# A change to a kernel

A Trainium2 kernel in raw Bass. Each change is traced through the code before it is run; then its result is given, and at the end why.

## The inputs

The reference program's inputs, by name, type and shape:

~~~text
x: float32 [128, 64, 128]
ctx_1024: float32 [128, 64, 128]
mask_BxSxS2_bf1: bool [128, 64, 64]
g_xattn: float32 [4]
g_ffn: float32 [4]
L0_xattn_Wq: float32 [128, 1024]
L0_xattn_Wk: float32 [128, 1024]
L0_xattn_Wv: float32 [128, 1024]
L0_xattn_Wo: float32 [1024, 128]
L0_ffn_W_sw: float32 [128, 8]
L0_ffn_b_sw: float32 [8]
L0_ffn_W1: float32 [8, 128, 512]
L0_ffn_b1: float32 [8, 512]
L0_ffn_W2: float32 [8, 512, 128]
L0_ffn_b2: float32 [8, 128]
L1_xattn_wq: float32 [128, 128]
L1_xattn_bq: float32 [128]
L1_xattn_wk: float32 [128, 128]
L1_xattn_bk: float32 [128]
L1_xattn_wv: float32 [128, 128]
L1_xattn_bv: float32 [128]
L1_xattn_wo: float32 [128, 128]
L1_xattn_bo: float32 [128]
L1_ffn_w1: float32 [512, 128]
L1_ffn_b1: float32 [512]
L1_ffn_w2: float32 [128, 512]
L1_ffn_b2: float32 [128]
L2_xattn_Wq: float32 [128, 128]
L2_xattn_bq: float32 [128]
L2_xattn_Wk: float32 [128, 128]
L2_xattn_bk: float32 [128]
L2_xattn_Wv: float32 [128, 128]
L2_xattn_bv: float32 [128]
L2_xattn_Wo: float32 [128, 128]
L2_xattn_bo: float32 [128]
L2_ffn_router_kernel_DE: float32 [128, 8]
L2_ffn_kernel_gating_EDF: float32 [8, 128, 256]
L2_ffn_kernel_up_EDF: float32 [8, 128, 256]
L2_ffn_kernel_down_EFD: float32 [8, 256, 128]
L3_xattn_Wq: float32 [128, 128]
L3_xattn_bq: float32 [128]
L3_xattn_Wk: float32 [128, 128]
L3_xattn_bk: float32 [128]
L3_xattn_Wv: float32 [128, 128]
L3_xattn_bv: float32 [128]
L3_xattn_Wo: float32 [128, 128]
L3_xattn_bo: float32 [128]
L3_ffn_Wg: float32 [128, 8]
L3_ffn_W1: float32 [8, 128, 512]
L3_ffn_b1: float32 [8, 512]
L3_ffn_W2: float32 [8, 512, 128]
L3_ffn_b2: float32 [8, 128]
~~~

## The kernel

This version passes the check below. Parts that the changes do not touch are left out, as marked.

~~~python
from contextlib import ExitStack
import numpy as np
import concourse.bass as bass
from concourse import mybir
P = 128
ALU = mybir.AluOpType
ACT = mybir.ActivationFunctionType
F32 = mybir.dt.float32
BF16 = mybir.dt.bfloat16
U8 = mybir.dt.uint8
I32 = mybir.dt.int32
U32 = mybir.dt.uint32
AX = mybir.AxisListType
BATCH, SEQ, D = 128, 64, 128
# ... lines 15 to 19 left out
FF = 512
# ... lines 21 to 54 left out
    def par(self, s, buffers=2):
        return (self.t - s) % buffers
# ... lines 57 to 90 left out
    def sb(self, name, shape, dt=F32):
        return self.ctx.enter_context(self.nc.sbuf_tensor(f"{self.name}_{name}", shape, dt))
# ... lines 93 to 101 left out
        ph = Phase(nc, ctx, "setup")
# ... lines 103 to 122 left out
class Head:
    def __init__(self, ph, g, rows, ks, own):
        self.g, self.rows, self.ks, self.own = g, rows, ks, own
        self.got = ph.sb("got", [P, 2, ks, 2, D])
        self.term = ph.sb("term", [P, 2, 2, D])
        self.arrived = [ph.sem(f"arrived{k}") for k in range(2)]
        self.terms_done, self.partly, self.combined = ph.sems("terms_done partly combined")
    def gather(self, nc, pool, t, s, ready, count):
        g = self.g
        for k in range(self.ks):
            for tile in range(2):
                col = t.item(s) * 2 + tile
                pool.wait_ge(ready, count)
                wait(pool, self.terms_done, t.done(s + 2))
                pool.indirect_dma_start(self.got[:, t.par(s), k, tile, :], None, self.rows,
                                        bass.IndirectOffsetOnAxis(ap=g.get[k][:, col:col + 1], axis=0),
                                        bounds_check=self.rows.shape[0] - 1, oob_is_err=False).then_inc(self.arrived[t.par(s)], 16)
    def combine(self, nc, pool, t, s, ready, count):
        g, par, n = self.g, t.par(s), t.done(s)
        tiles = slice(t.item(s) * 2, t.item(s) * 2 + 2)
# ... lines 143 to 147 left out
        for k in range(2):
            last = nc.gpsimd.tensor_tensor(self.term[:, k, :, :], others[k], g.weight[k][:, tiles].unsqueeze(2).broadcast_to([P, 2, D]),
# ... lines 150 to 153 left out
        nc.gpsimd.tensor_tensor(self.term[:, 0, :, :], self.term[:, 0, :, :], self.term[:, 1, :, :], ALU.add).then_inc(self.partly, 1)
        pool.wait_ge(ready, count)
        wait(pool, self.partly, n)
        nc.gpsimd.tensor_tensor(xs, xs, self.term[:, 0, :, :], ALU.add).then_inc(self.combined, 1)
class Router:
# ... lines 159 to 171 left out
        self.chosen, self.before, self.of_batch = ph.sb("chosen", wide, BF16), ph.sb("before", [P, EXPERTS], BF16), ph.sb("of_batch", [P, EXPERTS])
# ... lines 173 to 182 left out
        self.ph, self.steps = ph, {}
# ... lines 184 to 207 left out
        g, par, k = self.g, t.par(s), self.tiles
# ... lines 209 to 235 left out
    def count(self, nc, pe, t, s, bank):
# ... lines 237 to 242 left out
        return nc.tensor.matmul(bank[:, 0:n], ones, self.before[:, :].unsqueeze(1).broadcast_to([P, BATCH_TILES, EXPERTS]),
# ... lines 244 to 262 left out
    def dve(self, nc, dve, t, s, updated, n_updated, read, n_read):
        g, k, V = self.g, self.tiles, nc.vector
# ... lines 265 to 270 left out
        def over(a):
            return a.unsqueeze(1).broadcast_to([P, BATCH_TILES, EXPERTS])
        def over_experts(a):
            return a.unsqueeze(2).broadcast_to([P, BATCH_TILES, EXPERTS])
# ... lines 275 to 337 left out
        if t.live(s + 1):
            dve.wait_ge(self.w_in, self.loads)
            wait(dve, self.rstd_done, n1)
            for tile in range(k):
                last = V.tensor_scalar(
                    g.xn[:, t.item(s + 1) * k + tile, :], g.x[:, t.item(s + 1) * k + tile, :],
                    self.mv[:, t.par(s + 1), tile, 0:1], self.rstd[:, t.par(s + 1), tile:tile + 1], ALU.subtract, ALU.mult)
            last.then_inc(self.xn_done, 1)
    def chain(self, count, name):
        at = [0]
        def link():
            at[0] += 1
            key = (name, at[0])
            if key not in self.steps:
                self.steps[key] = self.ph.sem(f"{name}{at[0]}")
            return self.steps[key], count
        return link
def beats(t, first, n):
    return max(0, min(t - first + 1, n))
def attention_split(nc, g, name, gate_col, wq, bq, wk, bk, wv, bv, wo, bo, kind, mask=None, head=None, router=None):
    ITEMS = TILES // 2
    SCALE = float(1.0 / np.sqrt(np.float32(8)))
    HIDE = float(2.0 ** 100)
    folded, stable = kind == "masked", kind == "stable"
    STAT, NORM, TURN, PROJ = 1, 2, 3, 4
    SCORE, PROB, OUT, STREAM = (5, 6, 7, 8) if stable else (5, 7, 8, 9)
    SLOTS_QK, SLOTS_CTX = 4, 8
    LAST = STREAM + 1
    with ExitStack() as ctx:
        ph = Phase(nc, ctx, name)
        head = head and Head(ph, g, *head)
        tail = router and Router(ph, g, *router, 2)
        wq_s, wk_s, wv_s = ph.sb("wq", [P, D]), ph.sb("wk", [P, D]), ph.sb("wv", [P, D])
        wo_s = ph.sb("wo", [P, 2, D]) if folded else ph.sb("wo", [P, D])
        bq_s, bk_s, bq_scaled = ph.sb("bq", [P, 1]), ph.sb("bk", [P, 1]), ph.sb("bq_scaled", [P, 1])
        bk_masked = ph.sb("bk_masked", [P, 4])
        bv_s, bv_three, bo_s = ph.sb("bv", [P, 1]), ph.sb("bv_three", [P, 3]), ph.sb("bo", [1, D])
        bias, bias_rest = ph.sb("bias", [3, 2, D]), ph.sb("bias_rest", [3, 2, D])
        bias_part, bias_rows = ph.sb("bias_part", [3, 3, 2, D], BF16), ph.sb("bias_rows", [3, 2, D], BF16)
        minus_ones = ph.sb("minus_ones", [P, 64], BF16)
        ctx_t = ph.sb("ctx_t", [P, SLOTS_CTX, 256])
        st, mv = ph.sb("st", [P, 2, 2, 6]), ph.sb("mv", [P, 2, 2, 2])
        var_eps, rstd = ph.sb("var_eps", [P, 2, 2]), ph.sb("rstd", [P, 2, 2])
        xn, xn_t = ph.sb("xn", [P, 2, 2, D]), ph.sb("xn_t", [P, 2, 256])
# ... lines 382 to 388 stand in the diff
            top, rest = ph.sb("top", [P, 4, 8]), ph.sb("top_rest", [P, 4, 8])
            split, top_d = ph.sb("split", [P, 4, 4, 8], BF16), ph.sb("top_d", [P, 2, 8, P], BF16)
        recip, ctx_out = ph.sb("recip", [P, 2, 16]), ph.sb("ctx_out", [P, 2, 2, D])
        ctx_out_t = None if folded else ph.sb("ctx_out_t", [P, 2, 2, 2, 64])
        if mask is not None:
            mask_raw = ph.sb("mask_raw", [P, 2, TILES, 64], U8)
            hide = ph.sb("hide", [P, 2, TILES, 64], BF16)
        X, Z = ph.ps("X", [P, 4, 512]), ph.ps("Z", [P, 4, 512])
        QK = X[:, 0, :] if stable else Z[:, 0, :]
        XV = Z[:, 1, :]
        TOP, RANKS, TURNED = X[:, 0, 0:P], X[:, 3 if stable else 0, 256:384], X[:, 3 if folded else 2, :]
        WO = X[:, 1:3, 0:P] if folded else X[:, 1, 0:256].rearrange("p (t d) -> p t d", t=2)
        (weights_in, cleared, widened, bias_filled, bias_copied, bias_chained, ready, hidden, stats_part, stats_done, eps_done, rstd_done, xn_done, xv_filled, xv_drained, qk_filled, q_ready, qk_drained,
         s_filled, top_done, hi_done, rest_done, mid_done, split_done, top_filled, diag_done, p_filled, relu_done, plus_done, log_done, prob_done,
         o_filled, recip_done, o_drained, turned_filled, turned_drained, wo_filled, wo_drained, ranks_filled, ranks_drained) = ph.sems(
            "weights_in cleared widened bias_filled bias_copied bias_chained ready hidden stats_part stats_done eps_done rstd_done xn_done xv_filled xv_drained qk_filled q_ready qk_drained "
            "s_filled top_done hi_done rest_done mid_done split_done top_filled diag_done p_filled relu_done plus_done log_done prob_done "
            "o_filled recip_done o_drained turned_filled turned_drained wo_filled wo_drained ranks_filled ranks_drained")
        ctx_in = [ph.sem(f"ctx_in{k}") for k in range(SLOTS_CTX)]
        q_masked = [ph.sem(f"q_masked{k}") for k in range(SLOTS_QK)]
        block = ctx.enter_context(nc.Block())
        ident = g.const[:, C_IDENT:C_IDENT + P]
        ones_bf = g.const_bf[0:3, C_ONES:C_ONES + P]
        LOADED = 16 * (8 + 3 * folded)
        T0 = LAST
        DEPTH = LAST + 6 if tail else LAST
        XV_BEATS, TURNED_FROM = ITEMS + PROB - TURN, T0 + 2 if folded else OUT
        TURNED_BEATS = (ITEMS + (T0 + 2 if tail else OUT)) - TURNED_FROM
        RANKS_BEATS = ITEMS + 1
        def turns(t):
            return (not folded and t.live(OUT)) or (tail and t.live(T0 + 2))
        def ranks(t):
            return tail and (t.live(T0 + 3) or tail.batch(t, T0 + 4))
        def reused(t, s, slots):
            return 16 * ((t.t - s) // slots + 1) if t.t >= s else 0
        @block.sync
        def _(sp):
            sp.dma_start(wq_s[:, :], wq).then_inc(weights_in, 16)
            sp.dma_start(wk_s[:, :], wk).then_inc(weights_in, 16)
            sp.dma_start(wv_s[:, :], wv).then_inc(weights_in, 16)
            sp.dma_start(bq_s[:, :], bq).then_inc(weights_in, 16)
            sp.dma_start(bk_s[:, :], bk).then_inc(weights_in, 16)
            if folded:
                sp.dma_start(bias[:, 0, :], bv.partition_broadcast(3)).then_inc(weights_in, 16)
                sp.dma_start(bias[:, 1, :], bo.partition_broadcast(3)).then_inc(weights_in, 16)
# ... lines 434 to 436 left out
                    sp.dma_start(mask_raw[:, h, :, :], mask[h]).then_inc(weights_in, 16)
            else:
                sp.dma_start(bv_s[:, :], bv.unsqueeze(1)).then_inc(weights_in, 16)
                sp.dma_start(bo_s[:, :], bo.unsqueeze(0)).then_inc(weights_in, 16)
                sp.dma_start(wo_s[:, :], wo).then_inc(weights_in, 16)
            if tail:
                tail.load(sp)
            sp.wait_ge(cleared, 1)
            def step(t):
                if t.live(2):
                    wait(sp, xv_filled, beats(t.t - 10 + PROB, TURN, XV_BEATS) if t.t >= 10 else 0)
                    slot = t.par(2, SLOTS_CTX)
                    sp.dma_start(ctx_t[:, slot, :], g.ctx_t[:, t.item(2) * 256:t.item(2) * 256 + 256]).then_inc(ctx_in[slot], 16)
                if t.live(PROJ):
                    slot, before = t.par(PROJ, SLOTS_QK), PROJ + SLOTS_QK
                    wait(sp, qk_drained if stable else q_ready, t.done(PROJ))
                    wait(sp, p_filled, t.done(before))
                    for j in range(4):
                        sp.dma_start(q_m[j:P:4, slot, j, :], q_t[j:P:4, slot, :]).then_inc(q_masked[slot], 16)
            for t in range(2, ITEMS + PROJ):
                step(Step(sp, ITEMS, t))
        @block.gpsimd
        def _(pool):
            nc.gpsimd.memset(q_m[:, :, :, :], 0.0).then_inc(cleared, 1)
            if folded:
                pool.wait_ge(weights_in, LOADED)
                nc.gpsimd.tensor_scalar(hide[:, 1, :, :], mask_raw[:, 1, :, :], HIDE, -HIDE, ALU.mult, ALU.add).then_inc(hidden, 1)
            def step(t):
                if t.live(NORM):
                    pool.wait_ge(ready, 1)
                    wait(pool, stats_done, t.done(NORM))
                    nc.gpsimd.tensor_tensor(var_eps[:, t.par(NORM), :], mv[:, t.par(NORM), :, 1], g.eps[:, 0:2], ALU.add).then_inc(eps_done, 1)
                    pool.wait_ge(ready, 1)
                    wait(pool, eps_done, t.done(NORM))
                    nc.gpsimd.tensor_tensor(rstd[:, t.par(NORM), :], var_eps[:, t.par(NORM), :], g.neg_half[:, 0:2],
                                            ALU.pow).then_inc(rstd_done, 1)
                if head and t.live(1):
                    head.combine(nc, pool, t, 1, ready, 1)
                if head and t.live(0):
                    head.gather(nc, pool, t, 0, ready, 1)
                if tail:
                    tail.pool(nc, pool, t, T0)
            pipeline(pool, ITEMS, T0 + tail.depth() if tail else NORM + 1, step)
            if tail:
                tail.finish(pool, ITEMS)
# ... lines 482 to 488 stand in the diff
            dve.wait_ge(weights_in, LOADED)
            V.tensor_scalar(bq_scaled[:, :], bq_s[:, :], SCALE, None, ALU.mult)
            V.tensor_tensor(bk_masked[:, :], g.const[:, C_JMASK:C_JMASK + 4], bk_s[:, :].broadcast_to([P, 4]), ALU.mult)
            if not folded:
                V.tensor_copy(bv_three[:, :], bv_s[:, :].broadcast_to([P, 3])).then_inc(widened, 1)
                dve.wait_ge(bias_filled, 1)
                V.memset(bias[:, 0, :], 0.0)
                V.tensor_copy(bias[:, 1, :], X[0:3, 1, 0:D]).then_inc(bias_copied, 1)
                dve.wait_ge(bias_copied, 1)
            V.tensor_copy(bias_part[:, 0, :, :], bias[:, :, :]).then_inc(bias_chained, 1)
            dve.wait_ge(bias_chained, 1)
            V.tensor_tensor(bias_rest[:, :, :], bias[:, :, :], bias_part[:, 0, :, :], ALU.subtract).then_inc(bias_chained, 1)
            dve.wait_ge(bias_chained, 2)
            V.tensor_copy(bias_part[:, 1, :, :], bias_rest[:, :, :]).then_inc(bias_chained, 1)
            dve.wait_ge(bias_chained, 3)
            V.tensor_tensor(bias_part[:, 2, :, :], bias_rest[:, :, :], bias_part[:, 1, :, :], ALU.subtract).then_inc(bias_chained, 1)
            dve.wait_ge(bias_chained, 4)
            V.tensor_scalar(bias[:, :, :], bias_part[:, 0, :, :], g.const[0:3, C_IDENT:C_IDENT + 1], None, ALU.mult).then_inc(bias_chained, 1)
            dve.wait_ge(bias_chained, 5)
            V.scalar_tensor_tensor(bias_rest[:, :, :], bias_part[:, 1, :, :], g.const[0:3, C_IDENT + 1:C_IDENT + 2], bias[:, :, :],
                                   ALU.mult, ALU.add).then_inc(bias_chained, 1)
            dve.wait_ge(bias_chained, 6)
            V.scalar_tensor_tensor(bias_rows[:, :, :], bias_part[:, 2, :, :], g.const[0:3, C_IDENT + 2:C_IDENT + 3], bias_rest[:, :, :],
                                   ALU.mult, ALU.add).then_inc(ready, 1)
            if folded:
                V.tensor_scalar(hide[:, 0, :, :], mask_raw[:, 0, :, :], HIDE, -HIDE, ALU.mult, ALU.add).then_inc(hidden, 1)
            if tail:
                tail.prepare(nc, dve)
            def normalise(t):
                dve.wait_ge(ready, 1)
                wait(dve, rstd_done, t.done(NORM))
                wait(dve, xv_filled, beats(t.t - 1, TURN, XV_BEATS))
                for tile in range(2):
                    last = V.tensor_scalar(xn[:, t.par(NORM), tile, :], g.x[:, t.item(NORM) * 2 + tile, :],
                                           mv[:, t.par(NORM), tile, 0:1], rstd[:, t.par(NORM), tile:tile + 1], ALU.subtract, ALU.mult)
                last.then_inc(xn_done, 1)
            def step(t):
                n = t.done(SCORE)
                if t.live(SCORE) and not stable:
                    dve.wait_ge(ready, 1)
                    wait(dve, s_filled, n)
                    V.tensor_reduce(top[:, :, :].rearrange("p r a -> p (r a)"), X[:, :, :].rearrange("p r (a k) -> p (r a) k", k=64),
                                    AX.X, ALU.max).then_inc(top_done, 1)
                    dve.wait_ge(ready, 1)
                    wait(dve, top_done, n)
                    wait(dve, top_filled, t.done(SCORE + 1))
                    V.tensor_copy(split[:, :, 0, :], top[:, :, :]).then_inc(hi_done, 1)
                    dve.wait_ge(ready, 1)
                    wait(dve, hi_done, n)
                    V.tensor_tensor(rest[:, :, :], top[:, :, :], split[:, :, 0, :], ALU.subtract).then_inc(rest_done, 1)
                    dve.wait_ge(ready, 1)
                    wait(dve, rest_done, n)
                    V.tensor_copy(split[:, :, 1, :], rest[:, :, :]).then_inc(mid_done, 1)
                    dve.wait_ge(ready, 1)
                    wait(dve, mid_done, n)
                    V.tensor_tensor(split[:, :, 2, :], rest[:, :, :], split[:, :, 1, :], ALU.subtract).then_inc(split_done, 1)
                if t.live(PROB) and stable:
                    for r in range(4):
                        dve.wait_ge(ready, 1)
                        wait(dve, relu_done, 4 * t.done(PROB) - 3 + r)
# ... lines 549 to 555 stand in the diff
                    dve.wait_ge(ready, 1)
                    wait(dve, recip_done, t.done(OUT))
                    if folded:
                        wait(dve, wo_filled, t.done(OUT + 2))
                    else:
                        wait(dve, turned_filled, beats(t.t - 2, TURNED_FROM, TURNED_BEATS))
                    for b in range(2):
                        last = V.tensor_tensor(ctx_out[:, t.par(OUT), b, :].rearrange("p (h c) -> p h c", c=8), o[:, b, :, 0:8],
                                               recip[:, b, :].unsqueeze(2).broadcast_to([P, 16, 8]), ALU.mult)
                    last.then_inc(o_drained, 1)
                if t.live(SCORE) and not stable:
                    dve.wait_ge(ready, 1)
                    wait(dve, top_filled, n)
                    wait(dve, p_filled, t.done(SCORE + 2))
                    V.tensor_tensor(top_d[:, t.par(SCORE), :, :], TOP.unsqueeze(1).broadcast_to([P, 8, P]),
                                    g.const[:, C_AMASK:C_AMASK + 8].unsqueeze(2).broadcast_to([P, 8, P]), ALU.mult).then_inc(diag_done, 1)
                if t.live(STREAM):
                    dve.wait_ge(ready, 1)
                    wait(dve, wo_filled, t.done(STREAM))
                    xs = g.x[:, t.item(STREAM) * 2:t.item(STREAM) * 2 + 2, :]
                    V.scalar_tensor_tensor(xs, WO, g.gate[:, gate_col:gate_col + 1], xs,
                                           ALU.mult, ALU.add).then_inc(wo_drained, 1)
                if t.live(NORM):
                    normalise(t)
                if t.live(STAT):
                    if head:
                        dve.wait_ge(ready, 1)
                        wait(dve, head.combined, t.done(STAT))
                    for tile in range(2):
                        last = V.bn_stats(st[:, t.par(STAT), tile, :], g.x[:, t.item(STAT) * 2 + tile, :])
                    last.then_inc(stats_part, 1)
                    dve.wait_ge(ready, 1)
                    wait(dve, stats_part, t.done(STAT))
                    for tile in range(2):
                        last = V.bn_aggr(mv[:, t.par(STAT), tile, :], st[:, t.par(STAT), tile, :])
                    last.then_inc(stats_done, 1)
                if tail:
                    if ranks(t):
                        dve.wait_ge(ready, 1)
                        wait(dve, ranks_filled, beats(t.t, T0 + 3, RANKS_BEATS))
                        if tail.batch(t, T0 + 4):
                            last = tail.read_counts(nc, RANKS[:, 64:128])
                        if t.live(T0 + 3):
                            last = tail.read_scores(nc, t, T0, RANKS[:, 0:16])
                        last.then_inc(ranks_drained, 1)
                    tail.dve(nc, dve, t, T0, wo_drained, t.done(T0), ranks_drained, beats(t.t, T0 + 3, RANKS_BEATS))
            for t in range(ITEMS + DEPTH - 1):
                step(Step(dve, ITEMS, t))
            if tail:
                tail.totals(nc, dve, ITEMS)
        @block.scalar
        def _(act):
            if stable:
                nc.scalar.preload_act_table_set("natural_log_exp_and_others")
            def step(t):
                n = t.done(PROB)
                if t.live(PROB):
                    for r in range(4):
                        act.wait_ge(ready, 1)
                        wait(act, p_filled, n)
                        wait(act, o_filled, t.done(PROB + 2))
                        if stable:
                            nc.scalar.activation(soft[:, t.par(PROB), r, :], Z[:, r, :], ACT.Relu, scale=-1.0).then_inc(relu_done, 1)
                        else:
                            nc.scalar.activation(prob_t[:, t.par(PROB), r, :], Z[:, r, :], ACT.Exp).then_inc(prob_done, 1)
                if t.live(PROJ):
                    act.wait_ge(ready, 1)
                    wait(act, qk_filled, t.done(PROJ))
                    wait(act, p_filled, t.done(PROJ + SLOTS_QK))
                    nc.scalar.activation(k_t[:, t.par(PROJ, SLOTS_QK), :], QK[:, 256:512], ACT.Identity, bias=bk_s[:, :])
                    last = nc.scalar.activation(q_t[:, t.par(PROJ, SLOTS_QK), :], QK[:, 0:256], ACT.Identity, bias=bq_scaled[:, :], scale=SCALE)
                    if not stable:
                        last.then_inc(q_ready, 1)
                        for j in range(4):
                            last = nc.scalar.activation(k_m[:, t.par(PROJ, SLOTS_QK), j, :], QK[:, 256:512], ACT.Identity,
                                                        bias=bk_masked[:, j:j + 1], scale=g.const[:, C_JMASK + j:C_JMASK + j + 1])
                    last.then_inc(qk_drained, 1)
                if t.live(PROB) and stable:
                    sf = soft[:, t.par(PROB), :, :].rearrange("p r n -> p (r n)")
                    act.wait_ge(ready, 1)
                    wait(act, relu_done, 4 * n)
                    nc.scalar.activation(sf, sf, ACT.Ln, bias=g.const[:, C_ONES:C_ONES + 1]).then_inc(log_done, 1)
                if t.live(TURN) or t.live(PROB):
                    act.wait_ge(ready, 1)
                    wait(act, xv_filled, beats(t.t, TURN, XV_BEATS))
# ... lines 641 to 647 stand in the diff
                    wait(act, log_done, n)
                    nc.scalar.activation(sf, sf, ACT.Exp, scale=-1.0).then_inc(prob_done, 1)
                if turns(t):
                    act.wait_ge(ready, 1)
                    wait(act, turned_filled, beats(t.t, TURNED_FROM, TURNED_BEATS))
                    if not folded and t.live(OUT):
                        last = nc.scalar.copy(ctx_out_t[:, t.par(OUT), :, :, :].rearrange("p t b q -> p b t q"),
                                              TURNED[:, 0:256].rearrange("p (b t q) -> p b t q", b=2, t=2))
                    if tail and t.live(T0 + 2):
                        last = nc.scalar.copy(tail.xn_t[:, t.par(T0 + 2), :, :], TURNED[:, 256:512].rearrange("p (k n) -> p k n", n=P))
                    last.then_inc(turned_drained, 1)
            for t in range(ITEMS + DEPTH - 1):
                step(Step(act, ITEMS, t))
        @block.tensor
        def _(pe):
            if not folded:
                pe.wait_ge(weights_in, LOADED)
                pe.wait_ge(widened, 1)
                nc.tensor.matmul(X[0:3, 1, 0:D], bv_three[:, :], wo_s[:, :], start=True, stop=False)
                nc.tensor.matmul(X[0:3, 1, 0:D], g.const[0:1, C_ONES:C_ONES + 3], bo_s[:, :], start=False, stop=True).then_inc(bias_filled, 1)
            def scores_read(t):
                if not stable:
                    wait(pe, top_done, t.done(SCORE))
            def bank_read(t, r):
                if stable:
                    wait(pe, plus_done, 4 * t.done(PROB) - 3 + r)
                else:
                    wait(pe, prob_done, 4 * t.done(PROB) - 3 + r)
            def step(t):
                if t.live(PROB):
                    slot = t.par(PROB, SLOTS_QK)
                    pe.wait_ge(ready, 1)
                    wait(pe, q_masked[slot], 4 * reused(t, PROB, SLOTS_QK))
                    if stable:
                        wait(pe, plus_done, 4 * t.done(PROB + 1))
                    else:
                        wait(pe, diag_done, t.done(PROB))
                        wait(pe, qk_drained, t.done(PROJ + 1))
                    wait(pe, xv_drained, beats(t.t - 1, TURN, XV_BEATS))
                    wait(pe, o_drained, t.done(OUT + 1))
                    if not stable:
                        for tile in range(2):
                            for b in range(2):
                                for r in range(4):
                                    rows = slice(32 * r, 32 * r + 32)
                                    nc.tensor.matmul(Z[64 * b:64 * b + 64, r, 256 * tile:256 * tile + 256], minus_ones[rows, :],
                                                     top_d[rows, t.par(PROB), 4 * tile:4 * tile + 4, 64 * b:64 * b + 64],
                                                     start=tile == 0, stop=False)
                    for tile in range(2):
                        for b in range(2):
                            for r in range(4):
                                rows = slice(32 * r, 32 * r + 32)
                                seq = slice(128 * tile + 64 * b, 128 * tile + 64 * b + 64)
                                last = nc.tensor.matmul(Z[64 * b:64 * b + 64, r, 256 * tile:256 * tile + 256], k_t[rows, slot, seq],
                                                        q_m[rows, slot, :, seq], start=stable and tile == 0, stop=tile == 1 and not folded)
                    if folded:
                        pe.wait_ge(hidden, 2)
                        for tile in range(2):
                            for r in range(4):
                                last = nc.tensor.matmul(Z[:, r, 256 * tile:256 * tile + 256], g.const_bf[:, C_IDENT:C_IDENT + P],
                                                        hide[:, 1, 2 * t.item(PROB) + tile, :].unsqueeze(1).broadcast_to([P, 4, 64]),
                                                        start=False, stop=tile == 1)
                    last.then_inc(p_filled, 1)
                if t.live(SCORE) and not stable:
# ... lines 712 to 719 left out
                    if folded:
                        pe.wait_ge(hidden, 2)
                        for tile in range(2):
                            for r in range(4):
                                nc.tensor.matmul(X[:, r, 256 * tile:256 * tile + 256], g.const_bf[:, C_IDENT:C_IDENT + P],
                                                 hide[:, 0, 2 * t.item(SCORE) + tile, :].unsqueeze(1).broadcast_to([P, 4, 64]),
                                                 start=tile == 0, stop=False)
                    for tile in range(2):
                        for b in range(2):
                            for r in range(4):
                                rows = slice(32 * r, 32 * r + 32)
                                seq = slice(128 * tile + 64 * b, 128 * tile + 64 * b + 64)
                                last = nc.tensor.matmul(X[64 * b:64 * b + 64, r, 256 * tile:256 * tile + 256], q_t[rows, slot, seq],
                                                        k_m[rows, slot, :, seq], start=not folded and tile == 0, stop=tile == 1)
                    last.then_inc(s_filled, 1)
                if t.live(PROJ):
                    pe.wait_ge(ready, 1)
                    wait(pe, ctx_in[t.par(PROJ, SLOTS_CTX)], reused(t, PROJ, SLOTS_CTX))
                    wait(pe, xv_drained, beats(t.t - 1, TURN, XV_BEATS))
                    wait(pe, qk_drained, t.done(PROJ + 1))
                    if not stable:
                        bank_read(t, 0)
                    nc.tensor.matmul(QK[:, 256:512], wk_s[:, :], ctx_t[:, t.par(PROJ, SLOTS_CTX), :], start=True, stop=True)
                    nc.tensor.matmul(QK[:, 0:256], wq_s[:, :], xn_t[:, t.par(PROJ), :], start=True, stop=True).then_inc(qk_filled, 1)
                if stable:
                    stream_out(t)
                if t.live(TURN) or t.live(PROB):
                    pe.wait_ge(ready, 1)
                    bank_read(t, 1)
                    wait(pe, xv_drained, beats(t.t - 1, TURN, XV_BEATS))
                    if t.live(TURN):
                        wait(pe, xn_done, t.done(TURN))
                        for tile in range(2):
                            last = nc.tensor.transpose(XV[:, P * tile:P * tile + P], xn[:, t.par(TURN), tile, :], ident)
                    if t.live(PROB):
                        if folded:
                            nc.tensor.matmul(XV[:, 256:512], ones_bf, bias_rows[:, 0, :].unsqueeze(1).broadcast_to([3, 2, D]),
                                             start=True, stop=False)
                        for tile in range(2):
                            last = nc.tensor.matmul(XV[:, 256 + P * tile:256 + P * tile + P], ctx_t[:, t.par(PROB, SLOTS_CTX), P * tile:P * tile + P],
                                                    wv_s[:, :], start=not folded, stop=not folded or tile == 1)
                    last.then_inc(xv_filled, 1)
                if t.live(OUT):
                    pe.wait_ge(ready, 1)
                    wait(pe, prob_done, t.done(OUT) if stable else 4 * t.done(OUT))
                    if stable:
# ... lines 766 to 783 stand in the diff
                if ranks(t):
                    pe.wait_ge(ready, 1)
                    scores_read(t)
                    wait(pe, turned_drained, beats(t.t - 1, TURNED_FROM, TURNED_BEATS))
                    wait(pe, ranks_drained, beats(t.t - 1, T0 + 3, RANKS_BEATS))
                    if not stable:
                        wait(pe, diag_done, t.done(SCORE + 1))
                    if t.live(T0 + 3):
                        last = tail.score(nc, pe, t, T0, RANKS[:, 0:16])
                    if tail.batch(t, T0 + 4):
                        wait(pe, tail.chosen_done, t.batches(T0 + 4, tail.nb))
                        last = tail.count(nc, pe, t, T0, RANKS[:, 64:128])
                    last.then_inc(ranks_filled, 1)
                if t.live(SCORE) and not stable:
                    pe.wait_ge(ready, 1)
                    wait(pe, split_done, t.done(SCORE))
                    if tail:
                        wait(pe, ranks_drained, beats(t.t - 1, T0 + 3, RANKS_BEATS))
                    nc.tensor.matmul(TOP, split[:, :, :, :].rearrange("p r s a -> p (r s a)"), g.const_bf[:, C_IDENT:C_IDENT + P],
                                     start=True, stop=True).then_inc(top_filled, 1)
                if turns(t):
                    pe.wait_ge(ready, 1)
                    scores_read(t)
                    wait(pe, turned_drained, beats(t.t - 1, TURNED_FROM, TURNED_BEATS))
                    if not folded and t.live(OUT):
                        wait(pe, o_drained, t.done(OUT))
                        for b in range(2):
                            last = nc.tensor.transpose(TURNED[:, P * b:P * b + P], ctx_out[:, t.par(OUT), b, :], ident)
                    if tail and t.live(T0 + 2):
                        last = tail.transpose(nc, pe, t, T0, TURNED[:, 256:512])
                    last.then_inc(turned_filled, 1)
            def stream_out(t):
                if t.live(STREAM):
                    pe.wait_ge(ready, 1)
                    scores_read(t)
                    wait(pe, wo_drained, t.done(STREAM + 1))
                    if not folded:
                        wait(pe, turned_drained, beats(t.t - 1, TURNED_FROM, TURNED_BEATS))
                    wait(pe, o_drained, t.done(STREAM))
                    if folded:
                        for tile in range(2):
                            nc.tensor.matmul(WO[:, tile, :], ones_bf, bias_rows[:, 1, :], start=True, stop=False)
                        for c in range(2):
                            for b in range(2):
                                for tile in range(2):
                                    rows = slice(64 * tile, 64 * tile + 64)
                                    last = nc.tensor.matmul(WO[64 * b:64 * b + 64, tile, :], ctx_out[rows, t.par(STREAM), b, c:P:2],
                                                            wo_s[rows, c, :], start=False, stop=c == 1)
                    else:
                        nc.tensor.matmul(WO, ones_bf, bias_rows[:, 1, :].unsqueeze(1).broadcast_to([3, 2, D]), start=True, stop=False)
# ... lines 834 to 839 left out
def attention_wide(nc, g, t_in, router):
    ITEMS, DEPTH = TILES, 8
    SCALE = 1.0 / 8.0
    with ExitStack() as ctx:
        ph = Phase(nc, ctx, "l0")
# ... lines 845 to 852 left out
        val = ph.sb("val", [P, 2, 2, 8, 64])
        prob = ph.sb("prob", [P, 4, 8, 2, 64])
        top, total, recip = ph.sb("top", [P, 2, 8]), ph.sb("total", [P, 8, 2]), ph.sb("recip", [P, 2, 8, 2])
# ... lines 856 to 904 left out
        def _(pool):
            def step(t):
                n0, n5 = t.done(0), t.done(5)
                if t.live(5):
                    pool.wait_ge(ready, 1)
                    wait(pool, recip_done, n5)
                    nc.gpsimd.tensor_tensor(prob[:, t.par(5, 4), :, :, :], prob[:, t.par(5, 4), :, :, :],
                                            recip[:, t.par(5), :, :].unsqueeze(3).broadcast_to([P, 8, 2, 64]), ALU.mult).then_inc(scaled, 1)
# ... lines 913 to 925 left out
        def _(dve):
# ... lines 927 to 930 left out
            def step(t):
# ... lines 932 to 937 left out
                if t.live(5):
# ... lines 939 to 944 left out
                    nc.vector.reciprocal(recip[:, t.par(5), :, :], total[:, :, :]).then_inc(recip_done, 1)
                if t.live(4):
# ... lines 947 to 952 left out
                    nc.vector.tensor_tensor(prob[:, t.par(4, 4), :, :, :].rearrange("p h a k -> p a h k"), S[:, :, :, :],
                                            top[:, :, :].unsqueeze(3).broadcast_to([P, 2, 8, 64]), ALU.subtract).then_inc(s_drained, 1)
                if t.live(6):
                    dve.wait_ge(ready, 1)
                    wait(dve, o_filled, n6)
                    for b in range(2):
                        rows = slice(64 * (1 - b), 64 * (1 - b) + 64)
                        last = nc.vector.tensor_copy(out_t[rows, t.par(6), :, b, :], O[rows, 1, :, :])
                    last.then_inc(o1_drained, 1)
                if t.live(2) or t.live(7) or t.live(10) or t.live(11) or tail.batch(t, 12):
# ... lines 963 to 972 left out
                    if t.live(7):
                        xs = g.x[:, bass.ds(t.item(7), 1), :]
                        last = nc.vector.scalar_tensor_tensor(xs, MISC[:, P:2 * P].unsqueeze(1), g.gate[:, 0:1], xs, ALU.mult, ALU.add)
# ... lines 976 to 978 left out
                if t.live(1):
# ... lines 980 to 982 left out
                    nc.vector.tensor_scalar(xn[:, t.par(1), :].unsqueeze(1), g.x[:, bass.ds(t.item(1), 1), :],
# ... lines 984 to 992 left out
        def _(act):
            def step(t):
# ... lines 995 to 1007 left out
                if t.live(5):
                    copy_out("v0", n5, val[:, t.par(5), 0, :, :])
                    copy_out("v1", n5, val[:, t.par(5), 1, :, :])
                if t.live(6):
                    act.wait_ge(ready, 1)
                    wait(act, o_filled, n6)
                    for b in range(2):
                        rows = slice(64 * b, 64 * b + 64)
                        last = nc.scalar.copy(out_t[rows, t.par(6), :, b, :], O[rows, 0, :, :])
# ... lines 1017 to 1024 left out
        def _(pe):
            def step(t):
                n3, n4, n5, n6, n7 = (t.done(s) for s in range(3, 8))
                ranks_next = tail.batch(t, 12)
                if t.live(3):
                    for c, (name, w) in enumerate((("k0", wk_s), ("k1", wk_s), ("q0", wq_s), ("q1", wq_s))):
# ... lines 1031 to 1072 left out
                if t.live(4):
# ... lines 1074 to 1077 left out
                    for k in range(8):
                        for b in range(2):
                            for h in range(2):
                                rows = slice(64 * h, 64 * h + 64)
# ... lines 1082 to 1084 left out
                if t.live(6):
# ... lines 1086 to 1091 left out
                    for k in range(8):
                        for b in range(2):
                            for h in range(2):
                                rows, side = slice(64 * h, 64 * h + 64), 64 * (h ^ b)
                                last = nc.tensor.matmul(O[side:side + 64, h, k, :], val[rows, t.par(6), b, k, :],
# ... lines 1097 to 1121 left out
def weigh(nc, g, name, kind, gate_col):
    T, E = TILES, EXPERTS
    ks = 2 if kind == "top2" else 1
    with ExitStack() as ctx:
        ph = Phase(nc, ctx, name)
# ... lines 1127 to 1140 left out
        V = nc.vector
# ... lines 1142 to 1151 left out
        def _(dve):
# ... lines 1153 to 1163 left out
            V.tensor_tensor(soft[:, :, :], g.logits[:, :, :], topv[:, :].unsqueeze(2).broadcast_to([P, T, E]),
                            ALU.subtract).then_inc(shifted, 1)
            if ks == 2:
# ... lines 1167 to 1171 left out
                then(V.tensor_tensor(blocks[:, :, :], total[:, :].unsqueeze(2).broadcast_to([P, E, 16]),
                                     g.const[:, C_BLK:C_BLK + 16].unsqueeze(1).broadcast_to([P, E, 16]), ALU.is_gt))
# ... lines 1174 to 1180 left out
                then(V.tensor_tensor(item_cmp[:, :, :], items.unsqueeze(2).broadcast_to([P, TOP2_TILES, E]),
                                     start[:, :].unsqueeze(1).broadcast_to([P, TOP2_TILES, E]), ALU.is_ge))
                then(V.tensor_reduce(expert[:, :], item_cmp[:, :, :], AX.X, ALU.add))
                then(V.tensor_tensor(item_cmp[:, :, :], item_cmp[:, :, :], nblk[:, :].unsqueeze(1).broadcast_to([P, TOP2_TILES, E]),
# ... lines 1185 to 1199 left out
                for k in range(ks):
                    then(V.tensor_tensor(cand[:, :, :], g.put_row[k][:, :].unsqueeze(2).broadcast_to([P, T, E]),
                                         start_row[:, :].unsqueeze(1).broadcast_to([P, T, E]), ALU.is_ge))
                    then(V.tensor_tensor(cand[:, :, :], cand[:, :, :], shift_step[:, :].unsqueeze(1).broadcast_to([P, T, E]), ALU.mult))
# ... lines 1204 to 1208 left out
                then(V.tensor_tensor(cand[:, :, :], g.logits[:, :, :], topv[:, :].unsqueeze(2).broadcast_to([P, T, E]), ALU.is_equal))
# ... lines 1210 to 1247 left out
def combine_and_store(nc, g, rows, out):
    GROUP = 4
    GROUPS = TILES // GROUP
    with ExitStack() as ctx:
        ph = Phase(nc, ctx, "combine")
        got, term = ph.sb("got", [P, 4, GROUP, D]), ph.sb("term", [P, 2, GROUP, D])
# ... lines 1254 to 1257 left out
        def tiles(n):
            return slice(n * GROUP, n * GROUP + GROUP)
# ... lines 1260 to 1269 left out
        def _(dve):
            for n in range(GROUPS):
# ... lines 1272 to 1274 left out
                nc.vector.tensor_tensor(term[:, n % 2, :, :], got[:, n % 4, :, :],
                                        g.weight[0][:, tiles(n)].unsqueeze(2).broadcast_to([P, GROUP, D]), ALU.mult).then_inc(term_done, 1)
                dve.wait_ge(term_done, n + 1)
                nc.vector.tensor_tensor(g.x[:, tiles(n), :], g.x[:, tiles(n), :], term[:, n % 2, :, :], ALU.add).then_inc(added, 1)
# ... lines 1279 to 1284 left out
def experts(nc, g, name, slots, rows, w1, b1, w2, b2, kind):
# ... lines 1286 to 1290 left out
    with ExitStack() as ctx:
        ph = Phase(nc, ctx, name)
# ... lines 1293 to 1299 left out
        X, Y, H = ph.ps("X", [P, 512]), ph.ps("Y", [P, 512]), ph.ps("H", [P, 4, 512])
# ... lines 1301 to 1354 left out
        def _(dve):
            nc.vector.memset(act_gate[:, :, :], 0.0).then_inc(go, 1)
            def step(t):
# ... lines 1358 to 1369 left out
                if t.live(3):
# ... lines 1371 to 1376 left out
                    else:
                        wait(dve, w2_in[t.par(3)], out_bias_landed)
                        nc.vector.scalar_tensor_tensor(yv, Y[:, :].rearrange("p (s d) -> p s d", s=SUB), 1.0 / C,
                                                       b2_s[:, t.par(3), :].unsqueeze(1).broadcast_to([P, SUB, D]),
# ... lines 1381 to 1440 left out
def bitlinear_ffn(nc, g, t_in):
    ITEMS, DEPTH, UNROLL = TILES // 2, 11, 4
    gate_col = 5
    with ExitStack() as ctx:
        ph = Phase(nc, ctx, "bit")
# ... lines 1446 to 1456 left out
        mult, deq = ph.sb("mult", [P, 2, 4, 2]), ph.sb("deq", [P, 2, 4, 2])
# ... lines 1458 to 1461 left out
        pre, term = ph.sb("pre", [P, 2, 2, FF]), ph.sb("term", [P, 2, D])
# ... lines 1463 to 1471 left out
        V = nc.vector
# ... lines 1473 to 1525 left out
        def _(dve):
# ... lines 1527 to 1549 left out
            def step(t):
                n0, n1, n3, n4, n5, n7, n8, n10, n11 = (t.done(s) for s in (0, 1, 3, 4, 5, 7, 8, 10, 11))
                if t.live(1):
                    dve.wait_ge(ready, 1)
                    wait(dve, rstd_done, n1)
                    for k in range(2):
                        last = V.tensor_scalar(xn[:, t.par(1, 4), k, :].unsqueeze(1), g.x[:, bass.ds(t.item(1) * 2 + k, 1), :],
# ... lines 1557 to 1587 left out
                if t.live(10):
# ... lines 1589 to 1591 left out
                    for k in range(2):
                        last = V.scalar_tensor_tensor(term[:, k, :], Y[:, P * k:P * k + P], deq[:, 1, t.par(10, 4), k:k + 1],
# ... lines 1594 to 1598 left out
                    V.tensor_tensor(xs, xs, term[:, :, :], ALU.add).then_inc(y_added, 1)
# ... lines 1600 to 1614 left out
        def _(act):
            def step(t):
# ... lines 1617 to 1637 left out
                if t.live(9):
                    act.wait_ge(ready, 1)
                    wait(act, ht_filled, n9)
                    nc.scalar.copy(hq_t[:, t.par(9), :, :], HT[:, :, :]).then_inc(ht_drained, 1)
# ... lines 1642 to 1697 left out
def build(nc, t, out):
    with ExitStack() as ctx:
# ... lines 1700 to 1709 left out
        def sb(name, shape, dt=F32):
            return ctx.enter_context(nc.sbuf_tensor(name, shape, dt))
# ... lines 1712 to 1718 left out
        def moe(n, slots, kind, act_kind, col):
            rows = nc.dram_tensor(f"rows{n}", [PAD_ROWS if kind == "top2" else TOKENS, D], F32).ap()
            weigh(nc, g, f"weigh{n}", kind, col)
# ... lines 1722 to 1736 left out
def lay_out(a):
# ... lines 1738 to 1744 left out
    for n, p, tr in (("L1", "L1_xattn_w", True), ("L2", "L2_xattn_W", False), ("L3", "L3_xattn_W", True)):
        for m in "qkvo":
            w = a[p + m]
            w = w.T if tr else w
            rows = slice(None)
# ... lines 1750 to 1782 left out
~~~

## The check

Each version is built for the chip and then run in the instruction-level simulator with its race detector on. The run must end, and the outputs must be finite and agree with the reference within bounds. A version can fail by a data race, a semaphore race, a deadlock, NaN or inf, wrong values, a read of memory that it has not written, or a refusal by the build. The simulator fills memory that was never written with NaN and refuses most reads of bytes that still belong to an earlier tile.

## Change 1, to the kernel above

~~~diff
--- before.py
+++ after.py
@@ -382,7 +382,7 @@
         q_t, k_t = ph.sb("q_t", [P, SLOTS_QK, 256]), ph.sb("k_t", [P, SLOTS_QK, 256])
         q_m = ph.sb("q_m", [P, SLOTS_QK, 4, 256])
         k_m = None if stable else ph.sb("k_m", [P, SLOTS_QK, 4, 256])
-        val = ph.sb("val", [P, 2, 2, 16, 9])
+        val = ph.sb("val", [P, 2, 2, 16, 2, 9])
         prob_t = ph.sb("prob_t", [P, 2, 4, 512])
         soft = ph.sb("soft", [P, 2, 4, 512]) if stable else None
         if not stable:
@@ -482,7 +482,9 @@
         @block.vector
         def _(dve):
             V = nc.vector
-            V.memset(val[:, :, :, :, :], 1.0)
+            V.memset(val[:, :, :, :, :, :], 0.0)
+            for b in range(2):
+                V.memset(val[64 * b:64 * b + 64, :, :, :, b, 8], 1.0)
             if not stable:
                 V.memset(split[:, :, :, :], 0.0)
                 V.memset(minus_ones[:, :], -1.0)
@@ -549,7 +551,7 @@
                         wait(dve, o_filled, t.done(PROB + 2))
                         V.tensor_scalar(prob_t[:, t.par(PROB), r, :], Z[:, r, :], 0.0, None, ALU.max).then_inc(plus_done, 1)
                 if t.live(OUT):
-                    o = Z[:, 2:4, 0:144].rearrange("p b (h c) -> p b h c", c=9)
+                    o = Z[:, 2, 0:288].rearrange("p (h b c) -> p b h c", b=2, c=9)
                     dve.wait_ge(ready, 1)
                     wait(dve, o_filled, t.done(OUT))
                     V.reciprocal(recip[:, :, :], o[:, :, :, 8]).then_inc(recip_done, 1)
@@ -641,7 +643,10 @@
                     if t.live(TURN):
                         last = nc.scalar.copy(xn_t[:, t.par(TURN), :], XV[:, 0:256])
                     if t.live(PROB):
-                        last = nc.scalar.copy(val[:, t.par(PROB), :, :, 0:8], XV[:, 256:512].rearrange("p (t h c) -> p t h c", t=2, c=8))
+                        for b in range(2):
+                            rows = slice(64 * b, 64 * b + 64)
+                            last = nc.scalar.copy(val[rows, t.par(PROB), :, :, b, 0:8],
+                                                  XV[rows, 256:512].rearrange("p (t h c) -> p t h c", t=2, c=8))
                     last.then_inc(xv_drained, 1)
                 if t.live(PROB) and stable:
                     act.wait_ge(ready, 1)
@@ -766,18 +771,15 @@
                         wait(pe, plus_done, 4 * t.done(OUT))
                     wait(pe, xv_drained, beats(t.t - 1, TURN, XV_BEATS))
                     bank_read(t, 2)
-                    bank_read(t, 3)
                     wait(pe, o_drained, t.done(OUT + 1))
                     terms = (prob_t, soft) if stable else (prob_t,)
                     for h in range(16):
                         for tile in range(2):
-                            for b in range(2):
-                                rows, side = slice(64 * b, 64 * b + 64), 64 * tile
-                                for k, term in enumerate(terms):
-                                    col = 256 * tile + 64 * (h % 4)
-                                    last = nc.tensor.matmul(Z[side:side + 64, 2 + b, 9 * h:9 * h + 9], term[rows, t.par(OUT), h // 4, col:col + 64],
-                                                            val[rows, t.par(OUT), tile, h, :],
-                                                            start=k == 0, stop=k == len(terms) - 1)
+                            col = 256 * tile + 64 * (h % 4)
+                            for k, term in enumerate(terms):
+                                last = nc.tensor.matmul(Z[64 * tile:64 * tile + 64, 2, 18 * h:18 * h + 18], term[:, t.par(OUT), h // 4, col:col + 64],
+                                                        val[:, t.par(OUT), tile, h, :, :].rearrange("p b c -> p (b c)"),
+                                                        start=k == 0, stop=k == len(terms) - 1)
                     last.then_inc(o_filled, 1)
                 if not stable:
                     stream_out(t)
~~~

### Trace

1. Hunks in order.
   - `val` goes from `[P, 2, 2, 16, 9]` to `[P, 2, 2, 16, 2, 9]`: 2304 to 4608 bytes per partition.
   - DVE set-up: one memset to 1.0 becomes a memset to 0.0 plus two memsets of 1.0 on 64 partitions each, at column 8 of plane `b`.
   - DVE OUT: `o` moves from banks 2 and 3 of `Z` (144 columns each) to bank 2, columns 0:288.
   - ACT: one copy into `val` becomes two, each on 64 partitions, into plane `b`.
   - PE OUT: `bank_read(t, 3)` goes. The matmuls contract over 128 rows, have 18 columns and write bank 2 only.

2. Space. The growth is 2304 bytes per partition in each `attention_split` phase. The sum cannot be formed, because the global buffers are left out.

3. Arithmetic. For masked and unmasked kinds, scores are written as `Z[64 * b:64 * b + 64, r, 256 * tile ...]`, so rows 64b to 64b+63 of `prob_t` hold the keys of batch b. Columns `256 * tile + 64 * (h % 4)` hold 64 queries of head h, with r = h//4. The new matmul for tile 0, h = 5 takes `term[:, par, 1, 64:128]` and 18 columns of `val[:, par, 0, 5]`, and writes `Z[0:64, 2, 90:108]`. Column 90 + 9b + c sums all 128 rows against `val[rows, 0, 5, b, c]`. Rows of the other batch must be zero there. ACT writes only `val[rows, t.par(PROB), :, :, b, 0:8]` with `rows = slice(64 * b, 64 * b + 64)`, so the off-diagonal half stays at the memset's 0.0. Column 8 is 1.0 only on rows of b. The sum and the denominator therefore equal the old ones. Could zero meet NaN in `term`? All 128 partitions and 512 columns of each r are written by Exp, or by Relu/Ln/Exp and the `max`, from fully written banks. No.

4. The reading view. `"p (h b c) -> p b h c", b=2, c=9` over 288 = 16·2·9 gives b step 9 and h step 18. For b = 1, h = 5 it starts at 99, which matches step 3. `o[:, :, :, 8]` is `[P, 2, 16]`, as is `recip`. `o[:, b, :, 0:8]` is `[P, 16, 8]`, as is the broadcast of `recip`. The last head writes 306 − 18 = 288 as its end, within the bank's 512 words.

5. Accumulation bits. In the stable kind each (h, tile) has `start=k == 0` and then a second matmul without it. The Trainium skill (PSUM page) says a start clears the bits of the whole bank on the quadrants written, not the data. With 18 columns per group, do the many starts in bank 2 break a sum? The two terms of a group are consecutive, and the other tile writes partitions 64:128, which are other quadrants. Each group ends before the next start on its quadrants, so finished data stays. In the one-term kinds nothing accumulates. Closed.

6. Operands. The stationary operand is `[128, 64]` fp32, the moving one is `[128, 18]` contiguous, and the output starts at partition 0 or 64. ACT reads 64 PSUM partitions starting at 0 or 64 and writes the same partitions, free shape 2×16×8 on both sides. The memset patterns are `[64, 2, 2, 16]`. GpSimd touches none of it. Legal.

7. The removed `bank_read(t, 3)`. It made PE wait for all four reads of the beat's PROB. PE OUT no longer writes bank 3, but the next beat's PROB matmul does, with start. What orders Exp of r = 3 at beat t before PE's write of `Z[..., 3, ...]` at t + 1?
   - Not stable (PROB = 7, OUT = 8): PROB at t + 1 has `wait(pe, xv_drained, beats(t.t - 1, TURN, XV_BEATS))`. TURN is 3 and XV_BEATS is ITEMS + 4.
   - First trip: at t = 8 it waits for beats(7, 3, ·) = 5. ACT's fifth increment is on the copy in beat 7, which follows the four Exps of beat 7 in ACT's queue.
   - A middle trip, t = 20: it waits for 17, the copy of beat 19.
   - Last PROB beat, t = ITEMS + 6: it waits for ITEMS + 3, the copy of beat ITEMS + 5, after PROJ has ended. The count still moves, since the copy runs on `t.live(TURN) or t.live(PROB)`.
   - The Trainium skill states that ScalarE's queue is strict FIFO, so the wait covers Exp r = 3.
   - Stable: PROB waits for `plus_done` at `4 * t.done(PROB + 1)`, all four DVE reads, and each of those follows its Relu through `relu_done`.
   Both kinds keep their order for bank 3.

8. Bank 2 itself. PE OUT still calls `bank_read(t, 2)`: `4 * t.done(PROB) - 1`, the third read of the beat. At t = 8 unstable that is 4·2 − 1 = 7, so r = 2 of the second item has been read. OUT's previous results are protected by `wait(pe, o_drained, t.done(OUT + 1))`, and the next PROB write by the same count. DVE reads `o` after `o_filled`, by which time ACT's read of bank 2 is over. ACT's next read waits for `p_filled`, which follows `o_drained`. No two engines meet in the bank. DVE now leaves bank 3 alone while ACT may still read r = 3, which removes an overlap rather than adding one.

9. `val` slots. The ACT copy for item i fills slot i % 2 in beat i + PROB. PE reads it in the next beat after `wait(pe, xv_drained, beats(t.t - 1, ...))`. The increment hangs on the b = 1 copy alone; the b = 0 copy is earlier in the same FIFO. Overwriting the slot at beat t follows `xv_filled` of beat t, whose matmul is queued on PE after OUT of beat t − 1, the slot's last reader. The Trainium skill says MATMULs start and complete in program order. Closed.

10. Are the constants visible? PE and ACT both wait for `ready` ≥ 1, incremented by a DVE instruction far behind the memsets, after several self-waits on `bias_chained`. The zeros and ones are written before any reader, and all bytes of `val` are covered by the first memset.

11. The new neighbours on DVE: memset 0.0 over everything, then 1.0 over part of the same bytes, with no wait between. This is write after write on one engine. Could the zero land last? The first writes 1152 elements per partition; the b = 0 plane's ones come straight behind. The Trainium skill calls VectorE's queue strict FIFO and describes a flush before the next op starts, but warns that this flush does not make a read after a write safe. Neither memset reads the other's bytes, so the documented stale-read case is absent; both write streams pass one pipe in order. The b = 1 memset also changes its start quadrant from 0 to 2, which by the held rule makes it wait for earlier Vector instructions. For the b = 0 pair no page states completion order of two overlapping writes outright, so a strict detector could object. This stays a residual risk, not a finding.

12. Weighing. Values, views and bank bits agree; the removed wait is covered by `xv_drained` and `plus_done`. The riskiest new access is PE's write of bank 3 after the lost `bank_read(t, 3)`, closed by `wait(pe, xv_drained, beats(t.t - 1, TURN, XV_BEATS))` in PROB. The only open matter is the overlapping memset pair, which would show as a data race. The forecast is a pass.

Verdict before the run: it passes the check (chance of passing: 78 in 100).

### Result

The version failed with a data race.

~~~text
RaceCondition: Single-core race (core 0)
WRITE(l1_val) without proper synchronization with prior op WRITE(l1_val) which is DVE instruction #1301, but this WRITE is only synchronized with DVE instructions through #1300.
Prior Instruction I-19226 : DVE Memset out=[dt.float32@l1_val_set:[[1152, 128], [1, 1152]]] mode=Const constant=0 
Current Instruction I-19227 : DVE Memset out=[dt.float32@l1_val_set+8:[[1152, 64], [18, 64]]] mode=Const constant=1065353216 
~~~

## Trying a fix

Step 11 found this: I-19226 is its zero memset, DVE #1301, over 1152 elements; I-19227 writes 1.0 at `l1_val_set+8`, synchronised only through #1300. A completion wait must separate them. `bias_chained` supplies it without another semaphore, its printed waits rising by one.

~~~diff
--- before.py
+++ after.py
@@ -483,5 +483,6 @@
         def _(dve):
             V = nc.vector
-            V.memset(val[:, :, :, :, :, :], 0.0)
+            V.memset(val[:, :, :, :, :, :], 0.0).then_inc(bias_chained, 1)
+            dve.wait_ge(bias_chained, 1)
             for b in range(2):
                 V.memset(val[64 * b:64 * b + 64, :, :, :, b, 8], 1.0)
@@ -499,16 +500,16 @@
                 dve.wait_ge(bias_copied, 1)
             V.tensor_copy(bias_part[:, 0, :, :], bias[:, :, :]).then_inc(bias_chained, 1)
-            dve.wait_ge(bias_chained, 1)
+            dve.wait_ge(bias_chained, 2)
             V.tensor_tensor(bias_rest[:, :, :], bias[:, :, :], bias_part[:, 0, :, :], ALU.subtract).then_inc(bias_chained, 1)
-            dve.wait_ge(bias_chained, 2)
+            dve.wait_ge(bias_chained, 3)
             V.tensor_copy(bias_part[:, 1, :, :], bias_rest[:, :, :]).then_inc(bias_chained, 1)
-            dve.wait_ge(bias_chained, 3)
+            dve.wait_ge(bias_chained, 4)
             V.tensor_tensor(bias_part[:, 2, :, :], bias_rest[:, :, :], bias_part[:, 1, :, :], ALU.subtract).then_inc(bias_chained, 1)
-            dve.wait_ge(bias_chained, 4)
+            dve.wait_ge(bias_chained, 5)
             V.tensor_scalar(bias[:, :, :], bias_part[:, 0, :, :], g.const[0:3, C_IDENT:C_IDENT + 1], None, ALU.mult).then_inc(bias_chained, 1)
-            dve.wait_ge(bias_chained, 5)
+            dve.wait_ge(bias_chained, 6)
             V.scalar_tensor_tensor(bias_rest[:, :, :], bias_part[:, 1, :, :], g.const[0:3, C_IDENT + 1:C_IDENT + 2], bias[:, :, :],
                                    ALU.mult, ALU.add).then_inc(bias_chained, 1)
-            dve.wait_ge(bias_chained, 6)
+            dve.wait_ge(bias_chained, 7)
             V.scalar_tensor_tensor(bias_rows[:, :, :], bias_part[:, 2, :, :], g.const[0:3, C_IDENT + 2:C_IDENT + 3], bias_rest[:, :, :],
                                    ALU.mult, ALU.add).then_inc(ready, 1)
~~~

The ones now start only after the zero memset has completed; the two memsets of ones touch different partitions and need no order between them. The chain makes seven increments, and its waits run from 1 to 7, each after the increment it needs. No space or semaphore is added. A hidden fault in the changed bank 2 traffic, or a left-out wait on `bias_chained`, remains possible but unlikely. A pass is expected. Chance of passing: 87 in 100.

The patched version passed the check.

The pass confirms that a completion wait between the fill and the ones removes the reported race, and that no further fault shows in the simulator; the patched version was not run on a chip. This is a cure: the wait gives exactly the missing order, and the change stays whole. Later DVE set-up, such as the memset of `split`, also waits, though it does not touch `val`.

## Why change 1 failed

The deciding rule is the message's: DVE program order alone does not order overlapping writes, so a wait that covers the first write's completion, or an explicit drain, has to stand between them. If the zero landed last, it would erase the denominator's ones.

The original kernel set up `val` with one memset, so no second memset overlapped it.

Whether a chip is harmed is unclear: the Trainium skill's VectorE page says the flush is no data-visibility fence, and the stale results that it measures are of reads after writes. By its held rule the `b = 0` memset, which starts in the same quadrant, is not held on account of its output.

The trace in hindsight. Step 11 reached the exact pair and then let it go. It wrote that "both write streams pass one pipe in order", which takes strict FIFO order for proof that the first write is complete when the second issues. It also made the absence of the "documented stale-read case" count as a reason why write after write is safe. The same step left the `b = 0` pair open as "a residual risk", yet step 12 still forecast a pass.

The printed set-up code pointed the other way: the dependent DVE chain puts `dve.wait_ge(bias_chained, 1)` and its successors between instructions of one engine.

Step 10 is beside this point: `ready` orders later readers after the set-up, but does not order the two memsets with each other. Step 7's recount holds (5, 17, ITEMS + 3), and the patched version passes without restoring `bank_read(t, 3)`. Step 8's closing remark that the change "removes an overlap" is wrong, though it has no part in the failure: in the old code `bank_read(t, 3)` already kept DVE's read of `o` in bank 3 behind ACT's read of r = 3.

To carry over. When a change lets two DVE instructions write overlapping bytes, as a fill and a partial overwrite do, look for a semaphore wait between them that covers the first write's completion, since this checker does not accept DVE program order alone.
